# A change to a kernel

A Trainium2 kernel in raw Bass. Each change is traced through the code before it is run; then its result is given, and at the end why.

## The kernel

This version passes the check below. Parts that the changes do not touch are left out, as marked.

~~~python
from contextlib import ExitStack
import concourse.bass as bass
from concourse import mybir
F32 = mybir.dt.float32
F32R = mybir.dt.float32r
ACT = mybir.ActivationFunctionType
ALU = mybir.AluOpType
AX_X = mybir.AxisListType.X
P = 128
def preln_mamba2_moe_kernel(nc, x_d, wmain_d, wbc_d, wdt_d, par_d, bcpar_d, head_d, wo_d,
                            wbase_d, bbase_d, wrouter_d, lora_a_d, lora_b_d, out_d):
    NB, NT = x_d.shape[0], x_d.shape[1]
    T = NT * P
    HID = x_d.shape[3]
    KC = HID // P
    NTILE = wmain_d.shape[0]
    NG = wbc_d.shape[0]
    NR = NTILE // NG
    NH = 2 * NTILE
    HD = 64
    NE = wrouter_d.shape[2]
    RANK = P // NE
# ... lines 23 to 27 left out
    with ExitStack() as ctx:
# ... lines 29 to 34 left out
        xacc = sb("xacc", [P, NB, NT, HID])
        xhi = sb("xhi", [P, KC, T], F32R)
        xlo = sb("xlo", [P, KC, T], F32R)
        c_res = sb("c_res", [P, NG, T])
        b_res = sb("b_res", [P, NG, NT, P])
# ... lines 40 to 42 left out
        a_hi = sb("a_hi", [P, NT, NH], F32R)
        a_lo = sb("a_lo", [P, NT, NH])
# ... lines 45 to 52 left out
        a_neg = sb("a_neg", [P, 1])
        wdt_hi = sb("wdt_hi", [P, KC, NH], F32R)
        wdt_lo = sb("wdt_lo", [P, KC, NH], F32R)
        ident = sb("ident", [P, P])
        ones = sb("ones", [P, P])
        upto = sb("upto", [P, P])
        after = sb("after", [P, P])
# ... lines 60 to 62 left out
        whi = sb("whi", [P, 2, 2, KC, P], F32R)
        wlo = sb("wlo", [P, 2, 2, KC, P], F32R)
# ... lines 65 to 68 left out
        seg_hi = sb("seg_hi", [P, 2, 2, NT, P], F32R)
        seg_lo = sb("seg_lo", [P, 2, 2, NT, P], F32R)
        u = sb("u", [P, T])
        th = sb("th", [P, T])
        thg = sb("thg", [P, T])
        hs = sb("hs", [P, 2, T])
        sg = sb("sg", [P, 2, T])
        ex = sb("ex", [P, 2, NT, P])
        m_t = sb("m_t", [P, 2, 2, NT, P])
        sdo = sb("sdo", [P, 2, NS * P])
        x_dt = sb("x_dt", [P, NT, P])
# ... lines 80 to 86 left out
        sq = sb("sq", [P, T])
# ... lines 88 to 93 left out
        mean = sb("mean", [P, NB, NT])
        var_eps = sb("var_eps", [P, NB, NT])
        rstd = sb("rstd", [P, NB, NT])
        red = sb("red", [P, 8, NB * NT])
# ... lines 98 to 115 stand in the diff
        u_c, th_c = y1, thg
        exp_acs_d = nc.dram_tensor("exp_acs_scratch", [NH, T], F32, kind="Internal").ap()
        acc = [psum(f"acc{t}") for t in range(NT)]
        bank_a, bank_b, bank_c, bank_d = psum("bank_a"), psum("bank_b"), psum("bank_c"), psum("bank_d")
        def chunks(bank, lo=0, hi=NT):
            return bank[:, lo * P:hi * P].rearrange("p (c l) -> p c l", l=P)
        def heads_of(table, r, g, hi=NT):
            return table[:].rearrange("p c (r i g) -> p r c i g", r=NR, i=2)[:, r, 0:hi, :, g]
        def per_channel(cols, n):
# ... lines 125 to 131 stand in the diff
            "w_in0 w_in1 wo_in0 wo_in1 w_hi w_lo seg_rhs wo_scaled wo_hi wo_lo "
# ... lines 133 to 142 stand in the diff
                eng.sem_inc(s[name], 1)
        class Tile:
            def __init__(self, b, it, n):
                self.g, self.q, self.r = n % NG, n % 2, it + n // NG
                self.before = (b * NTILE + it * NG) + n
                self.n = it * NG + n
                self.pair = (b * (NTILE // 2) + it * (NG // 2)) + n // 2
                self.group = (b * NR + it) + n // NG
            def has_before(self, k=1):
                return not isinstance(self.n, int) or self.n >= k
        def done(eng, name, tile, k=1, each=1):
            eng.wait_ge(s[name], tile.before * each + (k + CREDIT.get(name, 0)))
        def steps(eng, b, step):
            def at(it, n, inside):
# ... lines 157 to 163 stand in the diff
                    at(it, n, True)
            for n in range((NR - 1) * NG + 2, NTILE + 1):
                at(0, n, False)
        def bc_steps(eng, b, step):
# ... lines 168 to 192 stand in the diff
                def bc(gp, g, h, j, half):
                    if gp is None:
                        return
                    if j >= 1:
                        sp.wait_ge(s["bc_lo"], b * NG + g)
                        sp.wait_ge(s["bc_hi"], b * NG + g)
                    sp.dma_start(wraw[:, (j + 1) % 2, :], wbc_d[gp]).then_inc(s[f"bc_in{(j + 1) % 2}"], 16)
# ... lines 200 to 207 left out
                def step(tp, ta, tb, tc):
                    if tp and not (isinstance(tp.n, int) and tp.n < 2):
                        sp.wait_ge(s["w_hi"], tp.before - 1)
                        sp.wait_ge(s["w_lo"], tp.before - 1)
                        sp.dma_start(wraw[:, tp.q, :], wmain_d[tp.n]).then_inc(s[f"w_in{tp.q}"], 16)
                    if tb:
                        if tb.has_before(2):
                            sp.wait_ge(s["wo_scaled"], tb.before - 1 + 1)
                        sp.dma_start(woraw[:, tb.q, :], wo_d[tb.n]).then_inc(s[f"wo_in{tb.q}"], 16)
                    if ta:
                        if ta.has_before(2):
                            done(sp, "y_off", ta, -1)
                        by_head = exp_acs_d.rearrange("(r i g) t -> r i g t", i=2, g=NG)
                        for i in range(2):
                            row = by_head[ta.r, i, ta.g, P:T] if isinstance(ta.r, int) else \
                                by_head[bass.ds(ta.r, 1), i, ta.g, P:T][0]
                            sp.dma_start(sdo[i * HD:(i + 1) * HD, ta.q, :], row.unsqueeze(0).to_broadcast([HD, NS * P]))\
# ... lines 225 to 232 stand in the diff
            for n, (row, t) in enumerate(FFN_ORDER):
                sp.wait_ge(s["f_add"], n + 1)
                sp.dma_start(out_d[row, t], xacc[:, row, t, :]).then_inc(s["out_done"], 16)
            sp.wait_ge(s["out_done"], 16 * NT * NB)
        @block.gpsimd
        def _(pool):
# ... lines 239 to 243 left out
            for e in range(NE):
                last = v.memset(rank8[:, e:e + 1], float(NE - e))
# ... lines 246 to 259 left out
            with pool.Fori(0, NB) as b:
                def bc(gp, g, h, j, half):
# ... lines 262 to 265 left out
                    if j >= 1:
                        pool.wait_ge(s["bc_pe"], (b * NG + g) * 2)
                    v.tensor_tensor(wlo[:, o].rearrange("p a k c -> p (a k c)"), wraw[:, o, :],
# ... lines 269 to 275 stand in the diff
                            done(pool, "y_sq", tc)
                            done(pool, "sq_acc", tc, 0)
                            v.tensor_tensor(sqacc[:], sqacc[:], sq[:], ALU.add).then_inc(s["sq_acc"], 1)
                        else:
                            done(pool, "y_sq", tc)
                            pool.sem_inc(s["sq_acc"], 1)
                    if tp:
# ... lines 283 to 293 stand in the diff
                                v.tensor_tensor(dst[:, tp.q, i], upto[:].unsqueeze(1).to_broadcast([P, NT, P]),
                                                col.unsqueeze(2).to_broadcast([P, NT, P]),
                                                ALU.mult).then_inc(s["seg_rhs"], 1)
                    if tc and tc.g == NG - 1:
                        pool.wait_ge(s["ms_done"], tc.group + 1)
                        v.tensor_tensor(rms[:], ms[:], neg_half[:, 0:NT], ALU.pow).then_inc(s["rms_done"], 1)
# ... lines 300 to 308 stand in the diff
            credit(act, "y_hi", "y_sq", "wo_scaled")
            act.wait_ge(s["consts_in"], 64)
            v.activation(a_neg[:], head[:, 1:2], ACT.Exp).then_inc(s["wdt_ready"], 1)
            v.activation(wdt_hi[:], wdt_raw, ACT.Copy).then_inc(s["wdt_ready"], 1)
            with act.Fori(0, NB) as b:
                for t in range(NT):
# ... lines 315 to 324 stand in the diff
                    v.activation(a_tok[:], chunks(acc[0]), ACT.Copy).then_inc(s["dt_tables"], 1)
                    v.activation(a_hi[:], chunks(acc[0]), ACT.Copy).then_inc(s["dt_tables"], 1)
                    act.wait_ge(s["dt_sums"], b * 3 + 3)
                    v.activation(exp_acs[:], bank_d[:], ACT.Exp).then_inc(s["dt_done"], 1)
                    v.activation(decay[:], chunks(acc[1]), ACT.Exp).then_inc(s["dt_done"], 1)
                    v.activation(chunk_decay[:], chunks(bank_c), ACT.Exp).then_inc(s["dt_done"], 1)
                def bc(gp, g, h, j, half):
# ... lines 332 to 340 left out
                    if g is not None:
                        banks = BC_BANKS[j % 2]
                        for k, dst in ((0, u), (1, u_c)):
                            act.wait_ge(s["bc_pe"], (b * NG + g) * 2 + (k + 1))
                            if j >= 1:
                                act.wait_ge(s["bc_silu"], (b * NG + g) * 2 + (k - 1))
# ... lines 347 to 360 stand in the diff
                        if ta.has_before():
                            done(act, "silu", ta, 0)
                        hp = hpar[:, bass.ds(ta.n, 1), :]
                        v.activation(u[:], bank_a[:], ACT.Identity, scale=hp[:, 0, TAP3:TAP3 + 1],
                                     bias=hp[:, 0, BIAS:BIAS + 1]).then_inc(s["u0"], 1)
                    if tc:
# ... lines 367 to 375 left out
                        else:
# ... lines 377 to 380 left out
                            v.activation(sq[:], yg[:], ACT.Square).then_inc(s["y_sq"], 1)
                    if tp:
# ... lines 383 to 388 stand in the diff
                        done(act, "conv", ta, 3, 3)
                        v.activation(th[:], u[:], ACT.Tanh).then_inc(s["tanh_h"], 1)
# ... lines 391 to 393 left out
                        v.activation(thg[:], bank_c[:], ACT.Tanh, scale=0.5).then_inc(s["tanh_g"], 1)
# ... lines 395 to 398 left out
                    if tb:
# ... lines 400 to 407 left out
                        v.activation(wohi[:], wop[:], ACT.Copy).then_inc(s["wo_hi"], 1)
                    if ta:
                        done(act, "seg_pe", ta, 2, 2)
# ... lines 411 to 428 stand in the diff
            credit(dve, "y_lo", "group_done")
            dve.wait_ge(s["consts_in"], 64)
            v.tensor_scalar(hpar[:], par[:, :, 0:5], 0.5, None, ALU.mult)
# ... lines 432 to 434 left out
            dve.wait_ge(s["wdt_ready"], 3)
            v.tensor_scalar(a_neg[:], a_neg[:], -1.0, None, ALU.mult).then_inc(s["wdt_ready"], 1)
# ... lines 437 to 442 stand in the diff
                even, odd = stats[:, :, :, 1], stats[:, :, :, 4]
                v.tensor_tensor(mv[:, 0], even, odd, ALU.add)
                v.tensor_tensor(mv[:, 1], even, odd, ALU.subtract)
                v.tensor_tensor(mv[:, 2], stats[:, :, :, 2], stats[:, :, :, 5], ALU.add).then_inc(s["ln_agg"], 1)
                dve.wait_ge(s["ln_agg"], m * 3 + 1)
                v.tensor_scalar(mean[:], mv[:, 0], 0.5, None, ALU.mult)
                v.scalar_tensor_tensor(out=mv[:, 3], in0=mv[:, 1], scalar=0.25, in1=mv[:, 1],
                                       op0=ALU.mult, op1=ALU.mult).then_inc(s["ln_agg"], 1)
                dve.wait_ge(s["ln_agg"], m * 3 + 2)
                v.scalar_tensor_tensor(out=mv[:, 4], in0=mv[:, 2], scalar=1.0 / HID, in1=mv[:, 3],
                                       op0=ALU.mult, op1=ALU.add).then_inc(s["ln_agg"], 1)
# ... lines 454 to 460 stand in the diff
                    v.tensor_scalar(xn[:, t, :], xacc[:, b, t, :], mean[:, b, t:t + 1], rstd[:, b, t:t + 1],
                                    ALU.subtract, ALU.mult).then_inc(s["ln_xn"], 1)
                for t in range(NT):
                    dve.wait_ge(s["ln_hi"], b * NT + (t + 1))
                    v.tensor_tensor(xlo[:, :, t * P:(t + 1) * P], chunks(acc[t], 0, KC),
# ... lines 466 to 474 stand in the diff
                                             op0=ALU.mult, op1=ALU.min), 2)
# ... lines 476 to 493 stand in the diff
                        for lag in range(1, 4):
                            for k, dst in ((0, u), (1, u_c)):
                                if lag == 1:
                                    dve.wait_ge(s["bc_u0"], (b * NG + g) * 2 + (k + 1))
                                else:
                                    dve.wait_ge(s["bc_conv"], (b * NG + g) * 6 + (2 * lag - 3 + k))
                                hp = hbcpar[:, bass.ds(g * 2 + k, 1), :]
                                v.scalar_tensor_tensor(out=dst[:, lag:T], in0=banks[k][:, 0:T - lag],
# ... lines 502 to 507 stand in the diff
                                        ALU.mult).then_inc(s["bc_g_done"], 1)
                    if g is not None:
                        for k, (src, t_src, dst) in enumerate(((u, th, hs[:, j % 2, :]), (u_c, th_c, c_res[:, g, :]))):
# ... lines 511 to 513 left out
                            v.scalar_tensor_tensor(out=dst, in0=t_src[:], scalar=1.0, in1=src[:],
                                                   op0=ALU.add, op1=ALU.mult).then_inc(s["bc_silu"], 1)
# ... lines 516 to 534 left out
                def join_group(tiles):
                    for t in tiles:
                        v.scalar_tensor_tensor(out=xacc[:, b, t, :], in0=acc[t][:], scalar=rms[:, t:t + 1],
                                               in1=xacc[:, b, t, :], op0=ALU.mult, op1=ALU.add)\
                            .then_inc(s["group_done"], 1)
                def step(tp, ta, tb, tc):
# ... lines 541 to 560 left out
                    if tc:
                        done(dve, "y_hi", tc)
                        if tc.has_before():
# ... lines 564 to 576 stand in the diff
                        done(dve, "tanh_g", ta)
                        v.scalar_tensor_tensor(out=sg[:, ta.q, :], in0=thg[:], scalar=1.0, in1=bank_c[:],
                                               op0=ALU.add, op1=ALU.mult).then_inc(s["sgate"], 1)
# ... lines 580 to 582 left out
                        v.tensor_tensor(m_t[:, ta.q, 0], ex[:, 0], g_res[:, ta.g], ALU.mult).then_inc(s["mdone"], 1)
# ... lines 584 to 604 left out
                        v.tensor_tensor(m_t[:, ta.q, 1], ex[:, 1], g_res[:, ta.g], ALU.mult).then_inc(s["mdone"], 1)
# ... lines 606 to 617 left out
                phase_end(dve, b, 1)
            layernorm(1)
            for row in range(NB):
# ... lines 621 to 633 stand in the diff
            fchain(v.reduce_sum(red[:, 1], picks[:, 1], AX_X), 4)
            fchain(v.reciprocal(red[:, 2], red[:, 1]), 5)
            fchain(v.tensor_tensor(picks[:, 3], picks[:, 1], wide(2), ALU.mult), 6)
# ... lines 637 to 648 left out
            v.reciprocal(red[:, 0], red[:, 7]).then_inc(s["f_v"], 1)
            v.tensor_tensor(picks[:, 9], picks[:, 4], wide(3), ALU.mult)
            fchain(v.tensor_tensor(picks[:, 10], picks[:, 7], wide(5), ALU.mult), 20)
# ... lines 652 to 664 stand in the diff
            for n, (row, t) in enumerate(FFN_ORDER):
                dve.wait_ge(s["f_base"], n + 1)
                dve.wait_ge(s["f_out"], n + 1)
                v.tensor_tensor(xacc[:, row, t, :], xacc[:, row, t, :], FFN_BANKS[row][t][:], ALU.add)\
                    .then_inc(s["f_add"], 1)
        @block.tensor
        def _(pe):
            v = nc.tensor
            credit(pe, "out_pe", "ssq_pe")
            def split_product(out, lhi, llo, rhi, rlo, start=True, stop=True):
                terms = [(lhi, rhi), (lhi, rlo), (llo, rhi)]
                for k in range(KC):
                    for j, (a, c) in enumerate(terms):
                        last = v.matmul(out, a(k), c(k), start=start and k == 0 and j == 0,
                                        stop=stop and k == KC - 1 and j == 2)
                return last
            def project(bank, w_hi, w_lo):
                return split_product(bank[:], w_hi, w_lo, lambda k: xhi[:, k, :], lambda k: xlo[:, k, :])
            def transposes(src, dst):
                for k in range(4):
                    last = v.transpose(dst[:, k * P:(k + 1) * P], src[:, k * P:(k + 1) * P], ident[:])
# ... lines 686 to 688 left out
            with pe.Fori(0, NB) as b:
                for t in range(NT):
                    pe.wait_ge(s["ln_xn"], b * NT + (t + 1))
# ... lines 692 to 701 stand in the diff
                        last = v.matmul(bank_d[:, c * P:(c + 1) * P], a_tok[:, c, :], upto[:], start=True, stop=True)
                    last.then_inc(s["dt_sums"], 1)
                    a_flat = a_tok[:].rearrange("p c h -> p (c h)")
                    v.matmul(acc[1][:], after[:], a_flat, start=True, stop=True).then_inc(s["dt_sums"], 1)
                    v.matmul(bank_c[:], ones[:], a_flat, start=True, stop=True).then_inc(s["dt_sums"], 1)
                def bc(gp, g, h, j, half):
                    if g is not None:
                        pe.wait_ge(s["bc_lo"], b * NG + (g + 1))
                        if j >= 2:
                            pe.wait_ge(s["bc_conv"], (b * NG + (g - 1)) * 6)
                        for k, bank in enumerate(BC_BANKS[j % 2]):
                            project(bank, lambda kc: whi[:, j % 2, k, kc, :],
# ... lines 714 to 729 stand in the diff
                                cc = c_res[:, h, c * P:(c + 1) * P]
                            else:
                                cc = c_res[:].rearrange("p g (c l) -> p g c l", l=P)[:, h, c, :]
                            last = v.matmul(bank_d[:, c * P:(c + 1) * P], hs[:, o, c * P:(c + 1) * P], cc,
                                            start=True, stop=True)
                        last.then_inc(s["bc_g"], 1)
                bc_steps(pe, b, bc)
                phase_end(pe, b, 0)
                def segment_sums(ta, i):
                    last = None
                    for k, rhs in enumerate((seg_hi, seg_lo)):
# ... lines 741 to 755 stand in the diff
                            done(pe, "y_off", tb, 0)
                        for c in range(NS):
                            last = v.matmul(bank_b[:, c * P:(c + 1) * P], b_res[:, tb.g, c, :], x_dec[:, c, :],
                                            start=True, stop=True)
                        last.then_inc(s["state_pe"], 1)
                    if ta:
                        if ta.has_before():
                            done(pe, "x_dt_done", ta, 0)
                        project(bank_c, lambda k: whi[:, ta.q, 0, k, :], lambda k: wlo[:, ta.q, 0, k, :])\
                            .then_inc(s["gate_pe"], 1)
                        done(pe, "seg_rhs", ta, 4, 4)
# ... lines 767 to 772 stand in the diff
                        for t in range(NT):
                            tok = slice(t * P, (t + 1) * P)
                            if tc.g == 0 and tc.has_before():
                                pe.wait_ge(s["group_done"], tc.group * NT + (t + 2 - NT))
                            v.matmul(acc[t][:], yhi[:, tok], wohi[:], start=tc.g == 0, stop=False)
# ... lines 778 to 794 stand in the diff
                            done(pe, "sgate", ta)
                        for t in range(NT):
                            last = v.matmul(bank_c[:, t:t + 1], sqacc[:, t * P:(t + 1) * P], ones[:, 0:1],
                                            start=True, stop=True)
                        last.then_inc(s["ssq_pe"], 1)
# ... lines 800 to 802 left out
                    if tb:
                        done(pe, "state_done", tb, 2 * NS - 1, 2 * NS - 1)
                        for c in range(1, NT):
                            last = v.matmul(bank_b[:, c * P:(c + 1) * P], state[:, c - 1, :],
                                            c_res[:, tb.g, c * P:(c + 1) * P], start=True, stop=True)
                        last.then_inc(s["yoff_pe"], 1)
                    if ta:
# ... lines 810 to 814 left out
                        transposes(hs[:, ta.q, :], bank_c).then_inc(s["tr_pe"], 1)
                steps(pe, b, step)
                phase_end(pe, b, 1)
            for row in range(NB):
                for t in range(NT):
# ... lines 820 to 858 stand in the diff
    f = {k[3:]: np.asarray(v) for k, v in inputs.items()}
    HID, NH, HD, NR, NG, N = 512, 128, 64, 8, 8, 128
    inter = NH * HD
# ... lines 862 to 872 left out
    conv = np.concatenate([f["attn_conv_w"][:, 0, :], f["attn_conv_b"][:, None]], axis=1)
# ... lines 874 to 876 left out
    bc = conv[inter:].reshape(2, NG, N, 5).transpose(2, 1, 0, 3).reshape(N, 2 * NG, 5)
# ... lines 878 to 883 left out
    return dict(
# ... lines 885 to 887 left out
        lora_b=f["ffn_B"].transpose(0, 2, 1).reshape(-1, HID),
# ... lines 889 to 904 left out
~~~

## The check

Each version is built for the chip and then run in the instruction-level simulator with its race detector on. The run must end, and the outputs must be finite and agree with the reference within bounds. A version can fail by a data race, a semaphore race, a deadlock, NaN or inf, wrong values, a read of memory that it has not written, or a refusal by the build. The simulator fills memory that was never written with NaN and refuses most reads of bytes that still belong to an earlier tile. The race detector takes semaphore waits and drains, with what follows from them, as order. Queue order serves between TensorE's matmuls and transposes, except in the row-tile case below; on another engine it does not order a compute instruction's write after an earlier compute instruction's read, whatever the distance. It also counts as data races, when nothing orders them, two engines on one PSUM bank and 32-partition quadrant, reads included; two matmuls from different row tiles of one tiling mode into one bank and quadrant; and two Pool instructions in which different Q7 cores both read or both write the same 16 partitions, the cores being counted from each operand's start partition. A wait on an engine's compute instruction covers its earlier compute instructions. Most reads of SBUF or PSUM bytes last written under another tensor's name are refused, padding included.

## Change 1, to the kernel above

~~~diff
--- before.py
+++ after.py
@@ -98,18 +98,21 @@
         xn = m_t[:].rearrange("p q i c l -> p (q i c l)").rearrange("p (t d) -> p t d", t=NT)
         ffn = c_res[:].rearrange("p g t -> p (g t)")
         w_base = ffn[:, 0:KC * HID].rearrange("p (k o) -> p k o", k=KC)
-        lora_a = ffn[:, 2048:2048 + KC * P].rearrange("p (k o) -> p k o", k=KC)
-        lora_b = ffn[:, 2560:2560 + HID]
-        b_base = ffn[:, 3072:3072 + HID]
-        w_router = ffn[:, 3584:3584 + KC * NE].rearrange("p (k o) -> p k o", k=KC)
+        SMALL = P + NE
+        w_small = ffn[:, 2048:2048 + KC * SMALL].rearrange("p (k o) -> p k o", k=KC)
+        lora_b = ffn[:, 2592:2592 + HID]
+        b_base = ffn[:, 3104:3104 + HID]
+        w_base_hi = whi[:].rearrange("p q a k c -> p (q a k c)").rearrange("p (k o) -> p k o", k=KC)
+        w_base_lo = wlo[:].rearrange("p q a k c -> p (q a k c)").rearrange("p (k o) -> p k o", k=KC)
         spare = g_res[:].rearrange("p g c l -> p (g c l)")
         ffn_xn = [xn, spare[:, 0:NT * HID].rearrange("p (t d) -> p t d", t=NT)]
         ffn_xt = [wraw[:].rearrange("p q (k t) -> p (q k) t", t=T),
                   spare[:, NT * HID:2 * NT * HID].rearrange("p (k t) -> p k t", t=T)]
         picks = b_res[:].rearrange("p g c l -> p (g c l)")[:, 0:12 * NB * NT * NE]\
             .rearrange("p (a t e) -> p a t e", a=12, e=NE)
-        comb_x = ex
-        comb_t = [u, th]
+        ffn_xhi = [xhi[:], seg_hi[:].rearrange("p q i c l -> p (q i) (c l)")]
+        ffn_xlo = [xlo[:], seg_lo[:].rearrange("p q i c l -> p (q i) (c l)")]
+        hw = ex[:].rearrange("p i c l -> p (i c) l")
         hw_t = [y1, sq]
         wdt_raw = u[:].rearrange("p (k h) -> p k h", k=KC)
         dt_t, a_t = sqacc, yg
@@ -125,7 +128,7 @@
             return cols.unsqueeze(3).to_broadcast([P, n, 2, HD])
         s = {k: sem(k) for k in (
             "consts_in consts_pool consts_ready wdt_ready "
-            "x_in phase "
+            "x_in0 x_in1 phase "
             "ln_stats ln_agg ln_var ln_rstd ln_xn ln_tr ln_hi ln_lo "
             "dt_pe dt_v dt_act dt_tr dt_tables dt_sums dt_done "
             "bc_in0 bc_in1 bc_hi bc_lo bc_pe bc_u0 bc_conv bc_th bc_silu bc_tr bc_g bc_b_done bc_g_done "
@@ -133,10 +136,12 @@
             "hs_pe gate_pe seg_pe tr_pe state_pe ydiag_pe yoff_pe out_pe ssq_pe "
             "u0 conv tanh_h tanh_g silu sgate exp_seg mdone exp_acs_out sdo_in0 sdo_in1 x_dt_done x_dec_done state_done "
             "y_skip y_off y_sum y_gated y_hi y_lo y_sq sq_acc ms_done rms_done group_done "
-            "ffn_in f_xn f_tr f_xt f_router f_lora f_base f_combt f_ct f_hw f_out f_v f_act f_add out_done").split()}
+            "ffn_in f_whi f_wlo f_xn f_tr f_xt f_xhi f_xlo f_small f_base f_hw f_hwt f_ht f_out f_v f_act f_add out_done").split()}
         BC_BANKS = [(bank_a, bank_b), (acc[2], acc[3])]
         FFN_ORDER = [(row, t) for row in reversed(range(NB)) for t in range(NT)]
         FFN_BANKS = [acc, [bank_a, bank_b, bank_c, bank_d]]
+        small_banks = [(lo, min(lo + 3, NB * NT), acc[lo // 3][:, 0:(min(lo + 3, NB * NT) - lo) * SMALL]
+                        .rearrange("p (t o) -> p t o", o=SMALL)) for lo in range(0, NB * NT, 3)]
         CREDIT = dict(out_pe=1, y_hi=1, y_sq=1, y_lo=1, sq_acc=1, ssq_pe=1, group_done=1, wo_scaled=1, phase=1)
         def credit(eng, *names):
             for name in names:
@@ -157,7 +162,7 @@
                 def tile(k):
                     return Tile(b, it, n + k) if inside or 0 <= n + k < NTILE else None
                 step(tile(2), tile(1), tile(0), tile(-1))
-            for n in range(-2, 2):
+            for n in range(-1, 2):
                 at(0, n, False)
             with eng.Fori(0, NR - 1) as it:
                 for n in range(2, NG + 2):
@@ -168,25 +173,26 @@
             half = b * (NG // 2)
             step(0, None, None, -1, half)
             step(1, 0, None, 0, half)
-            step(2, 1, 0, 1, half + 1)
+            step(2, 1, None, 1, half + 1)
+            step(3, 2, 0, 2, half + 1)
             with eng.Fori(0, (NG - 4) // 2) as it:
-                for j in (2, 3):
-                    step(it * 2 + (j + 1), it * 2 + j, it * 2 + (j - 1), j, (half + it) + (j + 1) // 2)
-            step(NG - 1, NG - 2, NG - 3, NG - 2, half + (NG - 1) // 2)
-            step(None, NG - 1, NG - 2, NG - 1, half)
-            step(None, None, NG - 1, NG, half)
+                for j in (3, 4):
+                    step(it * 2 + (j + 1), it * 2 + j, it * 2 + (j - 2), j, (half + it) + (j + 1) // 2)
+            step(None, NG - 1, NG - 3, NG - 1, half)
+            step(None, None, NG - 2, NG, half)
+            step(None, None, NG - 1, NG + 1, half)
         def phase_end(eng, b, k):
             eng.drain().then_inc(s["phase"], 1)
             eng.wait_ge(s["phase"], (b * 2 + k) * 4 + 5)
         block = ctx.enter_context(nc.Block())
         @block.sync
         def _(sp):
+            sp.dma_start(xacc[:, 0], x_d[0].rearrange("t p d -> p t d")).then_inc(s["x_in0"], 16)
             sp.dma_start(par[:], par_d).then_inc(s["consts_in"], 16)
             sp.dma_start(bcpar[:], bcpar_d).then_inc(s["consts_in"], 16)
             sp.dma_start(head[:], head_d).then_inc(s["consts_in"], 16)
             sp.dma_start(wdt_raw, wdt_d).then_inc(s["consts_in"], 16)
-            for row in range(NB):
-                sp.dma_start(xacc[:, row], x_d[row].rearrange("t p d -> p t d")).then_inc(s["x_in"], 16)
+            sp.dma_start(xacc[:, 1], x_d[1].rearrange("t p d -> p t d")).then_inc(s["x_in1"], 16)
             credit(sp, "phase")
             with sp.Fori(0, NB) as b:
                 sp.wait_ge(s["phase"], b * 8 + 1)
@@ -225,8 +231,8 @@
                                 .then_inc(s[f"sdo_in{ta.q}"], 16)
                 steps(sp, b, step)
             sp.wait_ge(s["phase"], NB * 8 + 1)
-            sp.dma_start(w_router, wrouter_d).then_inc(s["ffn_in"], 16)
-            sp.dma_start(lora_a, lora_a_d).then_inc(s["ffn_in"], 16)
+            sp.dma_start(w_small[:, :, P:SMALL], wrouter_d).then_inc(s["ffn_in"], 16)
+            sp.dma_start(w_small[:, :, 0:P], lora_a_d).then_inc(s["ffn_in"], 16)
             sp.dma_start(w_base, wbase_d).then_inc(s["ffn_in"], 16)
             sp.dma_start(lora_b, lora_b_d).then_inc(s["ffn_in"], 16)
             sp.dma_start(b_base, bbase_d).then_inc(s["ffn_in"], 16)
@@ -269,7 +275,6 @@
                                     whi[:, o].rearrange("p a k c -> p (a k c)").bitcast(F32),
                                     ALU.subtract).then_inc(s["bc_lo"], 1)
                 bc_steps(pool, b, bc)
-                phase_end(pool, b, 0)
                 def step(tp, ta, tb, tc):
                     if tc:
                         if tc.g:
@@ -283,11 +288,15 @@
                         done(pool, "w_hi", tp)
                         if tp.has_before(2):
                             done(pool, "gate_pe", tp, -1)
+                        elif tp.n == 0:
+                            pool.wait_ge(s["bc_pe"], (b * NG + (NG - 1)) * 2)
                         v.tensor_tensor(wlo[:, tp.q].rearrange("p a k c -> p (a k c)"), wraw[:, tp.q, :],
                                         whi[:, tp.q].rearrange("p a k c -> p (a k c)").bitcast(F32),
                                         ALU.subtract).then_inc(s["w_lo"], 1)
                         if tp.has_before(2):
                             done(pool, "seg_pe", tp, -2, 2)
+                        elif tp.n == 0:
+                            pool.wait_ge(s["dt_v"], b * 11 + 11)
                         for i in range(2):
                             for table, dst in ((a_hi[:].bitcast(F32), seg_hi), (a_lo[:], seg_lo)):
                                 col = table.rearrange("p c (r i g) -> p r c i g", r=NR, i=2)[:, tp.r, :, i, tp.g]
@@ -300,9 +309,13 @@
                     if tb:
                         done(pool, "wo_hi", tb)
                         v.tensor_tensor(wolo[:], wop[:], wohi[:].bitcast(F32), ALU.subtract).then_inc(s["wo_lo"], 1)
+                step(Tile(b, 0, 0), None, None, None)
+                phase_end(pool, b, 0)
                 steps(pool, b, step)
                 phase_end(pool, b, 1)
             layernorm(1)
+            pool.wait_ge(s["f_whi"], 1)
+            v.tensor_tensor(w_base_lo, w_base, w_base_hi.bitcast(F32), ALU.subtract).then_inc(s["f_wlo"], 1)
         @block.scalar
         def _(act):
             v = nc.scalar
@@ -315,10 +328,11 @@
                     act.wait_ge(s["ln_tr"], b * NT + (t + 1))
                     v.activation(xhi[:, :, t * P:(t + 1) * P], chunks(acc[t], 0, KC), ACT.Copy).then_inc(s["ln_hi"], 1)
                 def softplus():
-                    act.wait_ge(s["dt_v"], b * 13 + 2)
+                    act.wait_ge(s["dt_v"], b * 11 + 2)
                     v.activation(ex[:, 0], a_t[:].rearrange("p (c l) -> p c l", l=P), ACT.Exp).then_inc(s["dt_act"], 1)
-                    act.wait_ge(s["dt_v"], b * 13 + 4)
+                    act.wait_ge(s["dt_v"], b * 11 + 4)
                     v.activation(x_dt[:], ex[:, 1], ACT.Ln).then_inc(s["dt_act"], 1)
+                def dt_tables():
                     act.wait_ge(s["dt_tr"], b * 2 + 1)
                     v.activation(dt_tok[:], chunks(acc[1]), ACT.Copy).then_inc(s["dt_tables"], 1)
                     act.wait_ge(s["dt_tr"], b * 2 + 2)
@@ -347,14 +361,17 @@
                             hp = hbcpar[:, bass.ds(g * 2 + k, 1), :]
                             v.activation(dst[:], banks[k][:], ACT.Identity, scale=hp[:, 0, TAP3:TAP3 + 1],
                                          bias=hp[:, 0, BIAS:BIAS + 1]).then_inc(s["bc_u0"], 1)
+                    if j == 0:
+                        dt_tables()
+                    if j == NG + 1:
+                        step(Tile(b, 0, 0), None, None, None)
+                    if h is not None:
+                        act.wait_ge(s["bc_tr"], b * NG + (h + 1))
+                        v.activation(b_res[:, h], chunks(bank_c), ACT.Copy).then_inc(s["bc_b_done"], 1)
+                    if g is not None:
                         for k, (src, dst) in enumerate(((u, th), (u_c, th_c))):
                             act.wait_ge(s["bc_conv"], (b * NG + g) * 6 + (k + 5))
                             v.activation(dst[:], src[:], ACT.Tanh).then_inc(s["bc_th"], 1)
-                    if h is not None:
-                        act.wait_ge(s["bc_tr"], b * NG + (h + 1))
-                        v.activation(b_res[:, h], chunks(bank_c), ACT.Copy).then_inc(s["bc_b_done"], 1)
-                bc_steps(act, b, bc)
-                phase_end(act, b, 0)
                 def step(tp, ta, tb, tc):
                     if ta:
                         done(act, "hs_pe", ta)
@@ -383,6 +400,8 @@
                         act.wait_ge(s[f"w_in{tp.q}"], (tp.pair + 1) * 16)
                         if tp.has_before(2):
                             done(act, "gate_pe", tp, -1)
+                        elif tp.n == 0:
+                            act.wait_ge(s["bc_pe"], (b * NG + (NG - 1)) * 2)
                         v.activation(whi[:, tp.q].rearrange("p a k c -> p (a k c)"), wraw[:, tp.q, :],
                                      ACT.Copy).then_inc(s["w_hi"], 1)
                     if ta:
@@ -411,18 +430,22 @@
                         if ta.has_before():
                             done(act, "mdone", ta, 0, 2)
                         v.activation(ex[:, 1], chunks(bank_d), ACT.Exp).then_inc(s["exp_seg"], 1)
+                bc_steps(act, b, bc)
+                phase_end(act, b, 0)
                 steps(act, b, step)
                 phase_end(act, b, 1)
-            for row in range(NB):
-                for t in range(NT):
-                    act.wait_ge(s["f_tr"], row * NT + t + 1)
-                    v.activation(ffn_xt[row][:, :, t * P:(t + 1) * P], chunks(FFN_BANKS[row][t], 0, KC),
-                                 ACT.Copy).then_inc(s["f_xt"], 1)
+            for n in range(NB * NT):
+                row, t = divmod(n, NT)
+                act.wait_ge(s["f_tr"], n + 1)
+                v.activation(ffn_xt[row][:, :, t * P:(t + 1) * P], chunks(FFN_BANKS[row][t], 0, KC),
+                             ACT.Copy).then_inc(s["f_xt"], 1)
+            act.wait_ge(s["ffn_in"], 80)
+            v.activation(w_base_hi, w_base, ACT.Copy).then_inc(s["f_whi"], 1)
             act.wait_ge(s["f_v"], 3)
             v.activation(picks[:, 1], picks[:, 0], ACT.Exp).then_inc(s["f_act"], 1)
-            for row in range(NB):
-                act.wait_ge(s["f_combt"], row + 1)
-                v.activation(comb_t[row][:], acc[(0, 3)[row]][:], ACT.Copy).then_inc(s["f_ct"], 1)
+            for n, row in enumerate(reversed(range(NB))):
+                act.wait_ge(s["f_hwt"], n + 1)
+                v.activation(hw_t[row][:], (acc[3], acc[0])[n][:], ACT.Copy).then_inc(s["f_ht"], 1)
         @block.vector
         def _(dve):
             v = nc.vector
@@ -437,6 +460,8 @@
             v.tensor_tensor(wdt_lo[:], wdt_raw, wdt_hi[:].bitcast(F32), ALU.subtract).then_inc(s["wdt_ready"], 1)
             def layernorm(m):
                 for row in range(NB):
+                    if m == 0:
+                        dve.wait_ge(s[f"x_in{row}"], 16)
                     for t in range(NT):
                         v.bn_stats(stats[:, row, t, :], xacc[:, row, t, :]).then_inc(s["ln_stats"], 1)
                 dve.wait_ge(s["ln_stats"], (m + 1) * NT * NB)
@@ -454,7 +479,6 @@
                 dve.wait_ge(s["ln_agg"], m * 3 + 3)
                 v.tensor_scalar(var_eps[:], mv[:, 4], EPS, None, ALU.add).then_inc(s["ln_var"], 1)
                 dve.wait_ge(s["ln_rstd"], m + 1)
-            dve.wait_ge(s["x_in"], 16 * NB)
             layernorm(0)
             with dve.Fori(0, NB) as b:
                 for t in range(NT):
@@ -466,9 +490,9 @@
                                     xhi[:, :, t * P:(t + 1) * P].bitcast(F32), ALU.subtract).then_inc(s["ln_lo"], 1)
                 def chain(ins, k):
                     ins.then_inc(s["dt_v"], 1)
-                    dve.wait_ge(s["dt_v"], b * 13 + k)
+                    dve.wait_ge(s["dt_v"], b * 11 + k)
                 z, up, ln = (a.rearrange("p c l -> p (c l)") for a in (ex[:, 0], ex[:, 1], x_dt[:]))
-                pos, rcp = sg[:, 0, :], sg[:, 1, :]
+                pos, inv, lost = sg[:, 0, :], sg[:, 1, :], sq[:]
                 dve.wait_ge(s["dt_pe"], b + 1)
                 chain(v.tensor_scalar(dt_t[:], acc[0][:], head[:, 0:1], None, ALU.add), 1)
                 chain(v.scalar_tensor_tensor(out=a_t[:], in0=dt_t[:], scalar=-1.0, in1=dt_t[:],
@@ -476,18 +500,14 @@
                 v.tensor_scalar(pos, dt_t[:], 0.0, None, ALU.max).then_inc(s["dt_v"], 1)
                 dve.wait_ge(s["dt_act"], b * 2 + 1)
                 chain(v.tensor_scalar(up, z, 1.0, None, ALU.add), 4)
-                chain(v.tensor_scalar(a_t[:], up, -1.0, 1e-30, ALU.add, ALU.max), 5)
-                v.reciprocal(rcp, a_t[:]).then_inc(s["dt_v"], 1)
-                chain(v.scalar_tensor_tensor(out=sq[:], in0=up, scalar=1.0, in1=z,
-                                             op0=ALU.is_equal, op1=ALU.mult), 7)
-                v.tensor_tensor(pos, pos, sq[:], ALU.add).then_inc(s["dt_v"], 1)
+                v.scalar_tensor_tensor(out=lost, in0=up, scalar=-1.0, in1=z,
+                                       op0=ALU.add, op1=ALU.subtract).then_inc(s["dt_v"], 1)
+                chain(v.tensor_scalar(inv, z, -0.5, 1.0, ALU.mult, ALU.add), 6)
+                chain(v.tensor_tensor(lost, lost, inv, ALU.mult), 7)
+                chain(v.tensor_tensor(pos, pos, lost, ALU.subtract), 8)
                 dve.wait_ge(s["dt_act"], b * 2 + 2)
-                chain(v.tensor_tensor(ln, ln, z, ALU.mult), 9)
-                chain(v.tensor_tensor(ln, ln, rcp, ALU.mult), 10)
-                chain(v.tensor_tensor(dt_t[:], ln, pos, ALU.add), 11)
-                chain(v.tensor_scalar(a_t[:], dt_t[:], a_neg[:, 0:1], None, ALU.mult), 12)
-                dve.wait_ge(s["dt_tables"], b * 3 + 3)
-                v.tensor_tensor(a_lo[:], chunks(acc[0]), a_hi[:].bitcast(F32), ALU.subtract).then_inc(s["dt_v"], 1)
+                chain(v.tensor_tensor(dt_t[:], ln, pos, ALU.add), 9)
+                v.tensor_scalar(a_t[:], dt_t[:], a_neg[:, 0:1], None, ALU.mult).then_inc(s["dt_v"], 1)
                 def bc(gp, g, h, j, half):
                     if g is not None:
                         banks = BC_BANKS[j % 2]
@@ -502,6 +522,10 @@
                                                        scalar=hp[:, 0, TAP3 - lag:TAP3 - lag + 1],
                                                        in1=dst[:, lag:T], op0=ALU.mult, op1=ALU.add)\
                                     .then_inc(s["bc_conv"], 1)
+                    if j == 0:
+                        dve.wait_ge(s["dt_tables"], b * 3 + 3)
+                        v.tensor_tensor(a_lo[:], chunks(acc[0]), a_hi[:].bitcast(F32), ALU.subtract)\
+                            .then_inc(s["dt_v"], 1)
                     if h is not None:
                         dve.wait_ge(s["bc_g"], b * NG + (h + 1))
                         v.tensor_tensor(g_res[:, h], chunks(bank_d), upto[:].unsqueeze(1).to_broadcast([P, NT, P]),
@@ -564,13 +588,16 @@
                             done(dve, "out_pe", tc, 0)
                         v.tensor_tensor(ylo[:], yg[:], yhi[:].bitcast(F32), ALU.subtract).then_inc(s["y_lo"], 1)
                         if tc.g == 0 and tc.has_before():
-                            join_group(range(NT // 2, NT))
+                            join_group([2])
                     if tb:
                         carry(tb, 2)
                     if ta:
                         tap(ta, 2)
                     if ta:
                         tap(ta, 3)
+                    if tc and tc.g == 0 and tc.has_before():
+                        join_group([3])
+                    if ta:
                         done(dve, "tanh_h", ta)
                         v.scalar_tensor_tensor(out=hs[:, ta.q, :], in0=th[:], scalar=1.0, in1=u[:],
                                                op0=ALU.add, op1=ALU.mult).then_inc(s["silu"], 1)
@@ -621,13 +648,26 @@
                 for t in range(NT):
                     v.tensor_scalar(ffn_xn[row][:, t, :], xacc[:, row, t, :], mean[:, row, t:t + 1],
                                     rstd[:, row, t:t + 1], ALU.subtract, ALU.mult).then_inc(s["f_xn"], 1)
+            for n in range(NB * NT):
+                row, t = divmod(n, NT)
+                dve.wait_ge(s["f_tr"], n + 1)
+                v.tensor_copy(ffn_xhi[row][:, :, t * P:(t + 1) * P], chunks(FFN_BANKS[row][t], 0, KC))\
+                    .then_inc(s["f_xhi"], 1)
+            for n, (row, t) in enumerate(FFN_ORDER):
+                dve.wait_ge(s["f_xt"], row * NT + t + 1)
+                dve.wait_ge(s["f_xhi"], row * NT + t + 1)
+                tok = slice(t * P, (t + 1) * P)
+                v.tensor_tensor(ffn_xlo[row][:, :, tok], ffn_xt[row][:, :, tok],
+                                ffn_xhi[row][:, :, tok].bitcast(F32), ALU.subtract).then_inc(s["f_xlo"], 1)
             def fchain(ins, k):
                 ins.then_inc(s["f_v"], 1)
                 dve.wait_ge(s["f_v"], k)
             def wide(k):
                 return red[:, k].unsqueeze(2).to_broadcast([P, NB * NT, NE])
-            dve.wait_ge(s["f_router"], 1)
-            fchain(v.tensor_copy(picks[:, 2], acc[0][:, 0:NB * NT * NE].rearrange("p (t e) -> p t e", e=NE)), 1)
+            dve.wait_ge(s["f_small"], 1)
+            for lo, hi, products in small_banks:
+                last = v.tensor_copy(picks[:, 2, lo:hi], products[:, :, P:SMALL])
+            fchain(last, 1)
             fchain(v.reduce_max(red[:, 0], picks[:, 2], AX_X), 2)
             fchain(v.tensor_tensor(picks[:, 0], picks[:, 2], wide(0), ALU.subtract), 3)
             dve.wait_ge(s["f_act"], 1)
@@ -652,13 +692,11 @@
             fchain(v.tensor_tensor(picks[:, 11], picks[:, 9], picks[:, 10], ALU.add), 21)
             fchain(v.scalar_tensor_tensor(out=picks[:, 2], in0=picks[:, 11], scalar=SCALING, in1=wide(0),
                                           op0=ALU.mult, op1=ALU.mult), 22)
-            fchain(v.tensor_copy(comb_x[:].rearrange("p b t (e k) -> p (b t e) k", k=RANK),
-                                 picks[:, 2].rearrange("p t e -> p (t e)").unsqueeze(2)
-                                 .to_broadcast([P, NB * NT * NE, RANK])), 23)
-            for row in range(NB):
-                dve.wait_ge(s["f_ct"], row + 1)
-                dve.wait_ge(s["f_lora"], row + 1)
-                v.tensor_tensor(hw_t[row][:], acc[1 + row][:], comb_t[row][:], ALU.mult).then_inc(s["f_hw"], 1)
+            for lo, hi, products in small_banks:
+                v.tensor_tensor(hw[:, lo:hi].rearrange("p t (e k) -> p t e k", k=RANK),
+                                products[:, :, 0:P].rearrange("p t (e k) -> p t e k", k=RANK),
+                                picks[:, 2, lo:hi].unsqueeze(3).to_broadcast([P, hi - lo, NE, RANK]),
+                                ALU.mult).then_inc(s["f_hw"], 1)
             dve.wait_ge(s["ffn_in"], 80)
             for row, t in FFN_ORDER:
                 v.tensor_tensor(xacc[:, row, t, :], xacc[:, row, t, :], b_base, ALU.add).then_inc(s["f_out"], 1)
@@ -692,10 +730,14 @@
                     transposes(xn[:, t, :], acc[t]).then_inc(s["ln_tr"], 1)
                 pe.wait_ge(s["ln_lo"], (b + 1) * NT)
                 project(acc[0], lambda k: wdt_hi[:, k, :], lambda k: wdt_lo[:, k, :]).then_inc(s["dt_pe"], 1)
+                def project_hs(ta):
+                    done(pe, "w_lo", ta)
+                    project(bank_a, lambda k: whi[:, ta.q, 1, k, :], lambda k: wlo[:, ta.q, 1, k, :])\
+                        .then_inc(s["hs_pe"], 1)
                 def dt_tables():
-                    pe.wait_ge(s["dt_v"], b * 13 + 11)
+                    pe.wait_ge(s["dt_v"], b * 11 + 9)
                     transposes(dt_t[:], acc[1]).then_inc(s["dt_tr"], 1)
-                    pe.wait_ge(s["dt_v"], b * 13 + 12)
+                    pe.wait_ge(s["dt_v"], b * 11 + 10)
                     transposes(a_t[:], acc[0]).then_inc(s["dt_tr"], 1)
                     pe.wait_ge(s["dt_tables"], b * 3 + 2)
                     for c in range(NT):
@@ -714,16 +756,19 @@
                                     lambda kc: wlo[:, j % 2, k, kc, :]).then_inc(s["bc_pe"], 1)
                     if j == 1:
                         dt_tables()
+                    if j == NG + 1:
+                        pe.wait_ge(s["bc_conv"], (b * NG + (NG - 1)) * 6)
+                        project_hs(Tile(b, 0, 0))
                     if h is not None:
-                        o = (j - 1) % 2
+                        o = j % 2
                         pe.wait_ge(s["bc_silu"], (b * NG + h) * 2 + 1)
-                        if j == 1:
+                        if j == 2:
                             pe.wait_ge(s["dt_done"], b * 3 + 3)
                         else:
                             pe.wait_ge(s["bc_b_done"], b * NG + h)
                         transposes(hs[:, o, :], bank_c).then_inc(s["bc_tr"], 1)
                         pe.wait_ge(s["bc_silu"], (b * NG + h) * 2 + 2)
-                        if j > 1:
+                        if j > 2:
                             pe.wait_ge(s["bc_g_done"], b * NG + h)
                         for c in range(NT):
                             if isinstance(h, int):
@@ -741,15 +786,21 @@
                         last = v.matmul(bank_d[:], after_r[:], rhs[:, ta.q, i].rearrange("p c l -> p (c l)"),
                                         start=k == 0, stop=k == 1)
                     last.then_inc(s["seg_pe"], 1)
+                def y_diag(tb):
+                    done(pe, "mdone", tb, 2, 2)
+                    done(pe, "x_dt_done", tb)
+                    for c in range(NT):
+                        for i in range(2):
+                            last = v.matmul(bank_a[i * HD:(i + 1) * HD, c * P:(c + 1) * P],
+                                            x_dt[:, c, i * HD:(i + 1) * HD], m_t[:, tb.q, i, c, :],
+                                            start=True, stop=True)
+                    last.then_inc(s["ydiag_pe"], 1)
                 def step(tp, ta, tb, tc):
-                    if ta:
-                        done(pe, "w_lo", ta)
-                        if ta.has_before():
-                            if ta.has_before(2):
-                                done(pe, "y_skip", ta, -1)
-                            done(pe, "conv", ta, 0, 3)
-                        project(bank_a, lambda k: whi[:, ta.q, 1, k, :], lambda k: wlo[:, ta.q, 1, k, :])\
-                            .then_inc(s["hs_pe"], 1)
+                    if ta and ta.has_before():
+                        if ta.has_before(2):
+                            done(pe, "y_skip", ta, -1)
+                        done(pe, "conv", ta, 0, 3)
+                        project_hs(ta)
                     if tb:
                         done(pe, "x_dec_done", tb)
                         if tb.has_before():
@@ -767,6 +818,9 @@
                         if ta.has_before():
                             done(pe, "exp_seg", ta, 0, 2)
                         segment_sums(ta, 0)
+                    if tb and not ta:
+                        done(pe, "y_skip", tb, 0)
+                        y_diag(tb)
                     if tc:
                         done(pe, "wo_lo", tc)
                         done(pe, "y_lo", tc)
@@ -778,17 +832,9 @@
                             v.matmul(acc[t][:], yhi[:, tok], wolo[:], start=False, stop=False)
                             last = v.matmul(acc[t][:], ylo[:, tok], wohi[:], start=False, stop=tc.g == NG - 1)
                         last.then_inc(s["out_pe"], 1)
-                    if tb:
-                        done(pe, "mdone", tb, 2, 2)
-                        done(pe, "x_dt_done", tb)
-                        if ta:
-                            done(pe, "conv", ta, 3, 3)
-                        for c in range(NT):
-                            for i in range(2):
-                                last = v.matmul(bank_a[i * HD:(i + 1) * HD, c * P:(c + 1) * P],
-                                                x_dt[:, c, i * HD:(i + 1) * HD], m_t[:, tb.q, i, c, :],
-                                                start=True, stop=True)
-                        last.then_inc(s["ydiag_pe"], 1)
+                    if tb and ta:
+                        done(pe, "conv", ta, 3, 3)
+                        y_diag(tb)
                     if tc and tc.g == NG - 1:
                         done(pe, "sq_acc", tc)
                         if ta:
@@ -820,39 +866,39 @@
                     pe.wait_ge(s["f_xn"], row * NT + t + 1)
                     transposes(ffn_xn[row][:, t, :], FFN_BANKS[row][t]).then_inc(s["f_tr"], 1)
             pe.wait_ge(s["ffn_in"], 80)
-            pe.wait_ge(s["f_xt"], NT * NB)
-            for row in range(NB):
+            pe.wait_ge(s["f_xhi"], NT * NB)
+            for lo, hi, products in small_banks:
+                for n in range(lo, hi):
+                    row, t = divmod(n, NT)
+                    pe.wait_ge(s["f_xt"], n + 1)
+                    for k in range(KC):
+                        last = v.matmul(products[:, n - lo], ffn_xt[row][:, k, t * P:(t + 1) * P],
+                                        w_small[:, k, :], start=k == 0, stop=k == KC - 1)
+            last.then_inc(s["f_small"], 1)
+            def base(row, t):
+                tok = slice(t * P, (t + 1) * P)
+                split_product(FFN_BANKS[row][t][:], lambda k: ffn_xhi[row][:, k, tok], lambda k: ffn_xlo[row][:, k, tok],
+                              lambda k: w_base_hi[:, k, :], lambda k: w_base_lo[:, k, :], stop=False)
+            def experts(row, t):
+                v.matmul(FFN_BANKS[row][t][:], hw_t[row][:, t * P:(t + 1) * P], lora_b, start=False, stop=True)\
+                    .then_inc(s["f_base"], 1)
+            pe.wait_ge(s["f_wlo"], 1)
+            for t in range(NT):
+                pe.wait_ge(s["f_xlo"], t + 1)
+                base(1, t)
+            for n, row in enumerate(reversed(range(NB))):
+                pe.wait_ge(s["f_hw"], len(small_banks))
                 for t in range(NT):
-                    at = (row * NT + t) * NE
-                    for k in range(KC):
-                        last = v.matmul(acc[0][:, at:at + NE], ffn_xt[row][:, k, t * P:(t + 1) * P],
-                                        w_router[:, k, :], start=k == 0, stop=k == KC - 1)
-            last.then_inc(s["f_router"], 1)
-            for row in range(NB):
-                for k in range(KC):
-                    last = v.matmul(acc[1 + row][:], lora_a[:, k, :], ffn_xt[row][:, k, :],
-                                    start=k == 0, stop=k == KC - 1)
-                last.then_inc(s["f_lora"], 1)
-            def base(row):
-                for t in range(NT):
-                    for k in range(KC):
-                        v.matmul(FFN_BANKS[row][t][:], ffn_xt[row][:, k, t * P:(t + 1) * P], w_base[:, k, :],
-                                 start=k == 0, stop=False)
-            def experts(row):
-                pe.wait_ge(s["f_hw"], row + 1)
-                for t in range(NT):
-                    v.matmul(FFN_BANKS[row][t][:], hw_t[row][:, t * P:(t + 1) * P], lora_b, start=False, stop=True)\
-                        .then_inc(s["f_base"], 1)
-            base(1)
-            pe.wait_ge(s["f_v"], 23)
-            for row in range(NB):
-                for t in range(NT):
-                    last = v.transpose(acc[(0, 3)[row]][:, t * P:(t + 1) * P], comb_x[:, row, t, :], ident[:])
-                last.then_inc(s["f_combt"], 1)
-            experts(1)
-            pe.wait_ge(s["f_ct"], NB)
-            base(0)
-            experts(0)
+                    last = v.transpose((acc[3], acc[0])[n][:, t * P:(t + 1) * P], hw[:, row * NT + t, :], ident[:])
+                last.then_inc(s["f_hwt"], 1)
+            pe.wait_ge(s["f_ht"], 1)
+            for t in range(NT):
+                experts(1, t)
+            pe.wait_ge(s["f_ht"], NB)
+            pe.wait_ge(s["f_xlo"], NT * NB)
+            for t in range(NT):
+                base(0, t)
+                experts(0, t)
 _OUTS = [((2, 4, 128, 512), "float32")]
 def _layout(inputs):
     import numpy as np
~~~

### Trace

1. The diff, hunk by hunk.
- Aliases: `w_small` packs lora_a and router, with `lora_b`/`b_base` moved; `w_base_hi/lo` lie on `whi`/`wlo`, `ffn_xhi/xlo` on `xhi`/`seg_hi` and `xlo`/`seg_lo`, `hw` on `ex`.
- Semaphores: `x_in` splits into `x_in0/1`; new `f_whi f_wlo f_xhi f_xlo f_small f_hwt f_ht`; `small_banks` uses acc[0..2].
- `steps` starts at n=-1; `bc_steps` lets h lag g by 2; the SP load order changes.
- Pool, ACT and PE take the work of tile 0 before the phase-0 end.
- The dt chain goes from 13 to 11 `dt_v` counts; `dt_tables` on ACT is split from `softplus` and comes after the `bc_u0` activations of g=0, and `a_lo` on DVE moves into j=0.
- PE: `project_hs`, `y_diag`, `dt_tables` counts. DVE: `join_group` is split.
- FFN: ACT fills `ffn_xt` in fp32, DVE fills `ffn_xhi`, then `ffn_xlo`; base products become split products.

2. Offsets in `ffn`. The layout and the pick widths fit NE=8, so SMALL=136 and KC*SMALL=544. 2048+544=2592, lora_b ends at 3104, b_base at 3616, below NG*T=4096. Three products take 408 fp32 columns, within the 512 of a bank. The groups are 0-3, 3-6 and 6-8 on acc[0], acc[1], acc[2]. The packing is sound.

3. `bc_steps` with NG=8. The calls give j=-1..2, then the loop's two trips give (4,3,1),(5,4,2),(6,5,3),(7,6,4), then (None,7,5), (None,None,6), (None,None,7). Every gp, g and h runs 0..7 once. Is the `hs` slot still right? It is written with g%2 and read by h=j-2 with `o = j % 2`, the same parity. In step j DVE waits `bc_g` for h before it writes `hs[:, j % 2, :]` for g, so the read of the older block is complete. PE's `bank_c` transposes wait `bc_b_done` at b*NG+h, the previous copy. This holds.

4. The dt counts: add 1, a_t 2, pos 3, up 4, lost 5, inv 6, lost*inv 7, pos 8, dt_t 9, a_t 10, a_lo 11. PE waits b*11+9 and b*11+10, ACT b*11+2 and b*11+4, and Pool b*11+11 before it reads `a_lo`. The numbers agree.

Can j=0 deadlock? ACT issues `bc_u0` for g=0 and then waits `dt_tr`. PE supplies it at j=1 after projecting g=1, whose weights come from step j=0 (the ACT weight lines are left out). DVE's taps for g=0 need only `bc_u0`; afterwards it waits `dt_tables` at 3, which ACT raises with dt_tok, a_tok and a_hi. The printed lines show no cycle.

5. Tile 0 early. ACT waits `bc_pe` at (b*NG+7)*2, which covers g=6, the last reader of whi slot 0; Pool waits the same count for wlo. PE's `project_hs` waits `bc_conv` at (b*NG+7)*6, all taps of g=6, the last reads of bank_a, and then `w_lo`. ACT's whi write at j=9 comes before its wait on `bc_tr`, so PE is not held in a circle. The SP loads of tiles 0 and 1 are among lines left out, and nothing is concluded from them.

6. `y_diag` and `join_group`. With ta set, `y_diag` still waits conv count 3; without ta it waits `y_skip` for the preceding tile. Join [3] follows tap 3. PE's acc[3] matmul waits on group_done for it, and the taps need only hs_pe and u0, issued earlier on PE and ACT. The joined order 2, 3 keeps the counts. No cycle appears.

7. Layernorm input: DVE waits `x_in0`, then `x_in1`, at 16 before each row's bn_stats, and later accesses to xacc follow from these. That closes.

8. FFN transposes and who reads their banks. PE writes `transposes(ffn_xn[row][:, t, :], FFN_BANKS[row][t]).then_inc(s["f_tr"], 1)`.
ACT: `act.wait_ge(s["f_tr"], n + 1)`, then reads `chunks(FFN_BANKS[row][t], 0, KC)` into `ffn_xt`.
DVE: `dve.wait_ge(s["f_tr"], n + 1)`, then `v.tensor_copy(ffn_xhi[row]..., chunks(FFN_BANKS[row][t], 0, KC))`.
For n=0 both read acc[0], all 128 partitions, all 512 columns, once f_tr is 1. For n=3 both read acc[3] at f_tr=4; for n=7 both read bank_d at f_tr=8.

9. Does any wait order the two reads? DVE waits nothing of ACT here: `f_xt` is waited only in the next loop, before `f_xlo`. ACT waits nothing of DVE: `f_xhi` is waited by PE and by DVE's own `f_xlo` loop. ACT's next waits are `ffn_in` and `f_v` at 3, after its eight reads. DVE's earlier `f_xn` increments reach ACT through PE, but they precede the copy. So the pair is unordered in both directions for each n. The Trainium skill's PSUM page states that ScalarE and VectorE reads of one bank and quadrant collide, reads included, and return wrong data. The check counts the pair as a race. The layernorm phase is different: there DVE waits `ln_hi` before its read of acc[t], which ACT raises.

10. Remaining FFN, briefly. `w_base_lo` on Pool waits `f_whi`, and ACT waits `ffn_in` 80. `f_small` follows `f_xhi` at 8 and each `f_xt`, so acc[0..2] are free of both readers. DVE reads the products after `f_small`. The hw transposes go to acc[3] and acc[0] after `f_hw` 3. base(0,...) waits `f_ht` 2. The operands w_base_hi and lo are F32R views, written before `f_wlo` is met.

11. Weighing. The earlier phases show no printed fault. The ACT and DVE reads of each transposed bank are unordered on every schedule, and happen right after the same increment. The forecast is a data race, a PSUM bank conflict between ScalarE and VectorE, first on acc[0].

Verdict before the run: it fails with a data race (chance of passing: 4 in 100).

### Result

The version failed with a data race.

~~~text
PsumBankConflict: PSUM bank conflict (core 0): Activation READ(acc0) and the earlier DVE READ(acc0) both use PSUM bank 0, partitions 0-31, and nothing orders them: the earlier instruction is DVE instruction #2738 and engine Activation is only synchronized with DVE instructions through #2730.
Prior Instruction I-4537 : DVE TensorCopy wait:S[f_tr]>=1 out=[dt.float32r@xhi_set:[[2048, 128], [512, 4], [1, 128]]] in=[dt.float32@acc0_set:[[512, 128], [1, 512]]]  update:S[f_xhi]++1
Current Instruction I-2352 : ACT Activation wait:S[f_tr]>=1 out=[dt.float32@wraw_set:[[2048, 128], [512, 4], [1, 128]]] in=[dt.float32@acc0_set:[[512, 128], [1, 512]], 0, 1, 0] func=ActivationFunctionType.Copy  update:S[f_xt]++1
~~~

## Trying a fix

Steps 8 and 9 found this fault. The Activation copy I-2352 and the DVE TensorCopy I-4537 both wait only `f_tr` at 1 and both read acc0; Activation's knowledge of DVE stops at #2730, short of #2738. The same loop repeats the pair on all eight banks, so each iteration needs one order.

~~~diff
--- before.py
+++ after.py
@@ -651,5 +651,5 @@
             for n in range(NB * NT):
                 row, t = divmod(n, NT)
-                dve.wait_ge(s["f_tr"], n + 1)
+                dve.wait_ge(s["f_xt"], n + 1)
                 v.tensor_copy(ffn_xhi[row][:, :, t * P:(t + 1) * P], chunks(FFN_BANKS[row][t], 0, KC))\
                     .then_inc(s["f_xhi"], 1)
~~~

ACT raises `f_xt` to n + 1 only after its read of bank n, and that read follows `f_tr`, so the DVE copy is ordered after both the transpose and the ACT read. ACT then moves to other banks. PE needs only `f_xn` values that DVE has already issued, and ACT's wait on `f_v` comes after all eight copies, so no cycle arises. PE reuses the banks after `f_xhi` at 8. What remains is a later FFN fault that this one hid, or a value beyond bounds. Chance of passing: 92 in 100.

The patched version passed the check.

The run confirms that one order between the two copies of each bank is enough for the check; the patched version was not run on a chip. The patch cures the fault. It fixes ACT's copy of a bank before DVE's; the copies of different banks may still overlap. Having ACT wait for `f_xhi` at n + 1 before its copy, with DVE's wait left on `f_tr`, would also order each pair; both new waits together would deadlock.

## Why change 1 failed

The deciding rule, in the check and in the Trainium skill's PSUM page, is that two engines may not use one bank and quadrant with nothing ordering them, reads included. Before the change ACT was the only reader of these banks at this point, so a wait on `f_tr` alone was enough. The fault is real on a chip if the reads overlap: the page reports status 1004 and wrong data.

The trace in hindsight. Steps 8 and 9 decided it, and they hold. The recounts hold: 2048+544=2592, 3*136=408, eleven `dt_v` increments, and h running 0 to 7. The value NE=8 in step 2 rests on shapes not printed. Step 5 rightly set aside the unprinted SP loads. The patched version keeps all the earlier phases unchanged, so its pass also settles, for the simulator, the doubts closed in steps 2 to 7. Step 10's remark that `f_small` follows `f_xhi` at 8 holds for the patched version too, where PE still waits for it.

To carry over. When a second engine is added as reader of a PSUM bank and quadrant, check that waits or drains order it against the first reader, one way or the other, since reads by two engines on one bank and quadrant also conflict.
